# A change to a kernel

A Trainium2 kernel in raw Bass. Each change is traced through the code before it is run; then its result is given, and at the end why.

## The inputs

The reference program's inputs, by name, type and shape:

~~~text
dense_ctx: float32 [1024, 16]
ids: int32 [1024, 39]
tbl_0: float32 [12500, 16]
tbl_1: float32 [125000, 16]
tbl_2: float32 [1250, 16]
tbl_3: float32 [12500, 16]
tbl_4: float32 [12500, 16]
tbl_5: float32 [125000, 16]
tbl_6: float32 [12500, 16]
tbl_7: float32 [1250, 16]
tbl_8: float32 [1000, 16]
tbl_9: float32 [12500, 16]
tbl_10: float32 [125000, 16]
tbl_11: float32 [1250, 16]
tbl_12: float32 [12500, 16]
tbl_13: float32 [1250, 16]
tbl_14: float32 [125000, 16]
tbl_15: float32 [1000, 16]
tbl_16: float32 [12500, 16]
tbl_17: float32 [1250, 16]
tbl_18: float32 [1000, 16]
tbl_19: float32 [1000, 16]
tbl_20: float32 [1250, 16]
tbl_21: float32 [1000, 16]
tbl_22: float32 [1250, 16]
tbl_23: float32 [1000, 16]
tbl_24: float32 [125000, 16]
tbl_25: float32 [125000, 16]
tbl_26: float32 [1000, 16]
tbl_27: float32 [125000, 16]
tbl_28: float32 [125000, 16]
tbl_29: float32 [12500, 16]
tbl_30: float32 [1250, 16]
tbl_31: float32 [12500, 16]
tbl_32: float32 [1000, 16]
tbl_33: float32 [1000, 16]
tbl_34: float32 [12500, 16]
tbl_35: float32 [1250, 16]
tbl_36: float32 [125000, 16]
tbl_37: float32 [1250, 16]
tbl_38: float32 [1000, 16]
W_top1: float32 [272, 512]
b_top1: float32 [512]
W_top2: float32 [512, 256]
b_top2: float32 [256]
W_top3: float32 [256, 1]
L0_rec_W0: float32 [1521, 128]
L0_rec_W1: float32 [4992, 128]
~~~

## The kernel

This version passes the check below. Lines that stand in the diff are not repeated here, as marked.

~~~python
from contextlib import ExitStack
import numpy as np
import concourse.bass as bass
from concourse import mybir
F32 = mybir.dt.float32
F32R = mybir.dt.float32r
BF16 = mybir.dt.bfloat16
I32 = mybir.dt.int32
U32 = mybir.dt.uint32
ALU = mybir.AluOpType
ACT = mybir.ActivationFunctionType
P = 128
BATCH = 1024
NF = 39
D = 16
NO = 128
ND = 16
H1, H2 = 512, 256
STEP = 32
STEPS = BATCH // STEP
COLS = STEP * D
GROUP = 4
GROUPS = STEPS // GROUP
GB = GROUP * STEP
BLOCKS = COLS // P
STRIPS = 2
OWNERS = 4
MAIN, EXTRA = 36, 3
SLOTS = MAIN * STEP // P
# ... lines 30 to 45 stand in the diff
WT2_AT = 2 * H1
WTD_AT = WT2_AT + H1 // P * H2
WEIGHTS = WTD_AT + H1
MLP1, MLP2 = H1 // P, H2 // P
# ... lines 50 to 57 stand in the diff
    return np.eye(P, dtype=np.float32), own.reshape(P, OWNERS)
def build(nc, ids, tables, dense, w0a, w0b, w1, wt1, wt1d, wt2, wt3, b1, b2, eye_d, own_d, x_d, out):
    with ExitStack() as ctx:
        def sb(name, shape, dt=F32):
            return ctx.enter_context(nc.sbuf_tensor(name, shape, dt))
        def bank(name, *shape):
            return ctx.enter_context(nc.psum_tensor(name, [P, *shape], F32))
        def sem(name):
            return ctx.enter_context(nc.semaphore(name))
        idx = sb("idx", [P, 1 + GROUPS, GATHERS], I32)
        rows_at = sb("rows_at", [P, GROUPS, GATHERS], I32)
        own = sb("own", [P, OWNERS])
        eye = sb("eye", [P, P])
        zero = sb("zero", [STEP, D])
        ws_a = sb("ws_a", [P, CHUNKS, NO])
        ws_b = sb("ws_b", [P, CHUNKS, NO])
        ws_h = sb("ws_h", [P, CHUNKS, NO], F32R)
        ws_l = sb("ws_l", [P, CHUNKS, NO], F32R)
        w1_sb = sb("w1_sb", [P, NF, NO])
        weights = sb("weights", [P, WEIGHTS])
        wt3_sb = sb("wt3_sb", [P, MLP2])
        b1_sb = sb("b1_sb", [P, MLP1])
        b2_sb = sb("b2_sb", [P, MLP2])
        dense_sb = sb("dense_sb", [P, BATCH])
        emb = sb("emb", [P, EMBS, SLOTS, D])
# ... lines 83 to 90 stand in the diff
        prod = sb("prod", [P, 2, NM, GB])
        outs = sb("outs", [P, 2, 2 * GB])
        h1 = sb("h1", [P, MLP1, 2 * GB])
        h2 = sb("h2", [P, MLP2, 2 * GB])
        y = sb("y", [1, BATCH])
        x1_ps = bank("x1_ps", COLS)
        first_ps = bank("first_ps", COLS)
        products = [bank(f"products{i}", COLS) for i in range(RING)]
# ... lines 99 to 107 stand in the diff
            return slice(at, at + len(groups) * GB), slice(groups[0] * GB, (groups[-1] + 1) * GB)
        ids_loaded = [sem(f"ids_loaded{i}") for i in range(2)]
        ids_ready = sem("ids_ready")
        ws_loaded = sem("ws_loaded")
        consts_loaded = sem("consts_loaded")
        w1_loaded = sem("w1_loaded")
        weights_loaded = sem("weights_loaded")
        zeroed = sem("zeroed")
        zeros_written = sem("zeros_written")
        ws_ready = sem("ws_ready")
        gathered = [sem(f"gathered{i}") for i in range(EMBS)]
        extra_gathered = [sem(f"extra_gathered{i}") for i in range(2)]
        written = sem("written")
        extra_written = sem("extra_written")
        first_loaded = [sem(f"first_loaded{i}") for i in range(ZS)]
        first_ready = sem("first_ready")
        loaded = [[sem(f"loaded{i}_{j}") for j in range(len(LOADS))] for i in range(ZS)]
        made = sem("made")
        split_high = sem("split_high")
        split_low = sem("split_low")
        used = sem("used")
        x1_ready = sem("x1_ready")
        x1_turned = sem("x1_turned")
        x1t_ready = sem("x1t_ready")
        x_turned = sem("x_turned")
        xb_ready = sem("xb_ready")
        prod_done = sem("prod_done")
        prod_ready = sem("prod_ready")
        l2_done = sem("l2_done")
        outs_ready = sem("outs_ready")
        mlp_done = sem("mlp_done")
# ... lines 139 to 160 stand in the diff
            def write_extra(g):
                sp.wait_ge(extra_gathered[g % 2], 16 * EXTRA * (g // 2 + 1))
# ... lines 163 to 193 stand in the diff
            sp.dma_start(ws_a[:, :, :], w0a).then_inc(ws_loaded, 16)
            sp.dma_start(ws_b[:, :, :], w0b).then_inc(ws_loaded, 16)
            sp.dma_start(idx[:, 2:, :], ids[:, 2:, :]).then_inc(ids_loaded[1], 16)
# ... lines 197 to 226 stand in the diff
                batch = top_columns(u)[1]
                sp.wait_ge(mlp_copied, MLP * (u + 1))
                sp.dma_start(out[batch, :].rearrange("b a -> a b"), y[0:1, batch]).then_inc(stored, 16)
# ... lines 230 to 237 stand in the diff
                    pool.indirect_dma_start(
# ... lines 239 to 272 stand in the diff
                    last = nc.tensor.transpose(x1_ps[:, g * P:(g + 1) * P], x1[:, s % 2, g * P:(g + 1) * P],
                                               eye[:, :])
# ... lines 275 to 283 stand in the diff
                if half == 0:
                    pe.wait_ge(x1t_ready, s + 1)
                    pe.wait_ge(xb_ready, s + 1)
                    if s:
                        pe.wait_ge(prod_ready, 2 * s)
                else:
                    pe.wait_ge(prod_ready, 2 * s + 1)
                for i in range(2):
                    g = 2 * half + i
                    for q in range(STRIPS):
                        r = slice(64 * q, 64 * q + 64)
                        last = nc.tensor.matmul(prod_ps[:, q, i * OWNERS * NM:(i + 1) * OWNERS * NM],
                                                x1t[r, s % 2, g, :],
                                                xb[r, s % 2, g, :, :].rearrange("p b m -> p (b m)"),
                                                start=True, stop=True)
                last.then_inc(prod_done, 1)
            def layer2(g, begin, end):
                if begin == 0:
                    if g == 0:
                        pe.wait_ge(w1_loaded, 16 * W1_LOADS)
                    pe.wait_ge(prod_ready, 2 * GROUP * (g + 1))
                    if g:
                        pe.wait_ge(outs_ready, g)
                for m in range(begin, end):
                    last = nc.tensor.matmul(l2_ps[:, 0:GB], w1_sb[:, m, :], prod[:, g % 2, m, :],
                                            start=m == 0, stop=m == NF - 1)
                if end == NF:
                    last.then_inc(l2_done, 1)
            def top_layers(u, i):
                cols, batch = top_columns(u)
                n = MLP * u + i
                bank_ps = top_bank(u, i)
                if n == 0:
# ... lines 317 to 323 stand in the diff
                    pe.wait_ge(mlp_copied, n - 1)
                if i < MLP1:
                    nc.tensor.matmul(bank_ps, weights[0:ND, WTD_AT + i * P:WTD_AT + (i + 1) * P],
                                     dense_sb[0:ND, batch], start=True, stop=False)
                    for layer in range(2):
                        at = WT1_AT + layer * H1 + i * P
                        last = nc.tensor.matmul(bank_ps, weights[:, at:at + P], outs[:, layer, cols],
                                                start=False, stop=layer == 1)
                elif i < MLP1 + MLP2:
                    for j in range(MLP1):
                        at = WT2_AT + j * H2 + (i - MLP1) * P
                        last = nc.tensor.matmul(bank_ps, weights[:, at:at + P], h1[:, j, cols],
                                                start=j == 0, stop=j == MLP1 - 1)
                else:
                    for j in range(MLP2):
                        last = nc.tensor.matmul(bank_ps[0:1, :], wt3_sb[:, j:j + 1], h2[:, j, cols],
                                                start=j == 0, stop=j == MLP2 - 1)
                last.then_inc(mlp_done, 1)
# ... lines 342 to 404 stand in the diff
            def copy_x1t(s):
                act.wait_ge(x1_turned, s + 1)
                if s >= 2:
                    act.wait_ge(prod_done, 2 * (s - 1))
                nc.scalar.copy(x1t[:, s % 2, :, :].rearrange("p g n -> p (g n)"), x1_ps[:, :]
                               ).then_inc(x1t_ready, 1)
            def copy_prod(s, half):
                g = s // GROUP
                act.wait_ge(prod_done, 2 * s + half + 1)
                if s % GROUP == 0 and half == 0 and g >= 2:
                    act.wait_ge(l2_done, g - 1)
                b = s % GROUP * STEP + half * (STEP // 2)
                nc.scalar.copy(prod[:, g % 2, :, b:b + STEP // 2].rearrange("p m (q b) -> p m q b", q=STRIPS),
                               prod_ps[:, :, 0:2 * OWNERS * NM].rearrange("p q (b m) -> p m q b", m=NM)
                               ).then_inc(prod_ready, 1)
            def copy_outs(g):
                at = slice(g % 2 * GB, (g % 2 + 1) * GB)
                if g in (2, 4, 6):
                    act.wait_ge(mlp_done, MLP * (g // 2 - 1) + MLP1)
                nc.scalar.copy(outs[:, 0, at], prod[:, g % 2, NF, :])
                act.wait_ge(l2_done, g + 1)
                nc.scalar.copy(outs[:, 1, at], l2_ps[:, 0:GB]).then_inc(outs_ready, 1)
            def end_top(u, i):
                cols, batch = top_columns(u)
                n = MLP * u + i
                bank_ps = top_bank(u, i)
                act.wait_ge(mlp_done, n + 1)
                if i < MLP1:
                    last = nc.scalar.activation(h1[:, i, cols], bank_ps, ACT.Relu, bias=b1_sb[:, i:i + 1])
                elif i < MLP1 + MLP2:
                    j = i - MLP1
                    last = nc.scalar.activation(h2[:, j, cols], bank_ps, ACT.Relu, bias=b2_sb[:, j:j + 1])
                else:
# ... lines 438 to 456 stand in the diff
                if s:
                    copy_prod(s - 1, 0)
# ... lines 459 to 479 stand in the diff
            for i in range(MLP):
                end_top(4, i)
# ... lines 482 to 511 stand in the diff
                dve.wait_ge(x_turned, s + 1)
                if s >= 2:
# ... lines 514 to 520 stand in the diff
            def add_bases(begin, end):
                nc.vector.tensor_tensor(rows_at[:, begin:end, :], idx[:, 1 + begin:1 + end, :],
                                        idx[:, 0:1, :].broadcast_to([P, end - begin, GATHERS]),
                                        ALU.add).then_inc(ids_ready, 1)
            nc.vector.memset(zero[:, :], 0.0).then_inc(zeroed, 1)
            dve.wait_ge(ids_loaded[0], 16)
            add_bases(0, 1)
            dve.wait_ge(ids_loaded[1], 16)
            add_bases(1, GROUPS)
            dve.wait_ge(consts_loaded, 16 * CONSTS)
            for i in range(2):
                nc.vector.tensor_copy(xb[:, i, :, :, NF], own[:, :].unsqueeze(1).broadcast_to([P, BLOCKS, OWNERS]))
            dve.wait_ge(ws_loaded, 32)
            nc.vector.tensor_tensor(ws_a[:, :, :], ws_a[:, :, :], ws_b[:, :, :], ALU.add).then_inc(ws_ready, 1)
# ... lines 535 to 547 stand in the diff
    nc = bacc.Bacc("TRN2", target_bir_lowering=False, num_devices=1)
    arrays = {}
    def given(name, a):
        name = "in_" + name
        arrays[name] = np.ascontiguousarray(a)
        return nc.dram_tensor(name, arrays[name].shape, mybir.dt.from_np(arrays[name].dtype),
                              kind="ExternalInput").ap()
    tables = [np.asarray(inputs[f"tbl_{f}"]) for f in range(NF)]
    begins = np.cumsum([0] + [len(t) for t in tables])[:NF]
    half, block, strip, owner = np.meshgrid(range(2), range(2), range(STRIPS), range(OWNERS), indexing="ij")
    place = (16 * half + 8 * strip + 4 * block + owner).reshape(STEP)
    by_step = np.asarray(inputs["ids"]).reshape(STEPS, STEP, NF)[:, place]
    def columns(extras, mains):
        mains = mains.reshape(-1, GROUP, P, SLOTS).transpose(2, 0, 1, 3).reshape(P, -1, GROUP * SLOTS)
        return np.concatenate([extras.transpose(1, 0, 2), mains], axis=2)
    ids = columns(by_step[:, :, MAIN:].reshape(GROUPS, GB, EXTRA),
                  by_step[:, :, :MAIN].transpose(0, 2, 1).reshape(GROUPS, GROUP, MAIN, STEP))
    bases = columns(np.broadcast_to(begins[MAIN:], (1, GB, EXTRA)),
                    np.broadcast_to(begins[:MAIN, None], (1, GROUP, MAIN, STEP)))
    ids = np.concatenate([bases, ids], axis=1).astype(np.int32)
    w0 = np.asarray(inputs["L0_rec_W0"]).reshape(NF, NF, NO)
    w0a = np.zeros((P, CHUNKS, NO), np.float32)
    w0b = np.zeros((P, CHUNKS, NO), np.float32)
    for f in range(NF):
        for shift in range(CHUNKS * BANDS):
            p = (f + shift) % NM
            if p < NF and (2 * shift < NM or f < p):
                row, c = BANDS * f + shift // CHUNKS, shift % CHUNKS
                w0a[row, c] = w0[f, p]
                if p != f:
                    w0b[row, c] = w0[p, f]
    wt1 = np.asarray(inputs["W_top1"])
    eye, own = constants()
    args = [given("ids", ids), given("tables", np.concatenate(tables)),
            given("dense", np.asarray(inputs["dense_ctx"]).T),
            given("w0a", w0a), given("w0b", w0b), given("w1", inputs["L0_rec_W1"]),
            given("wt1", wt1[:2 * NO]), given("wt1d", wt1[2 * NO:]), given("wt2", inputs["W_top2"]),
            given("wt3", np.asarray(inputs["W_top3"]).reshape(H2 // P, P).T),
            given("b1", np.asarray(inputs["b_top1"]).reshape(H1 // P, P).T),
            given("b2", np.asarray(inputs["b_top2"]).reshape(H2 // P, P).T),
            given("eye", eye), given("own", own)]
    rows = nc.dram_tensor("rows", (SCRATCH, ROWS, COLS), F32, kind="Internal").ap()
    out = nc.dram_tensor("out_y", (BATCH, 1), F32, kind="ExternalOutput").ap()
    build(nc, *args, rows, out)
    r = run_bass_kernel_spmd(nc, [arrays], core_ids=[0])
    return r.results[0]["out_y"]
~~~

## The check

Each version is built for the chip and then run in the instruction-level simulator with its race detector on. The run must end, and the outputs must be finite and agree with the reference within bounds. A version can fail by a data race, a semaphore race, a deadlock, NaN or inf, wrong values, a read of memory that it has not written, or a refusal by the build. The simulator fills memory that was never written with NaN and refuses most reads of bytes that still belong to an earlier tile. The race detector takes semaphore waits and drains, with what follows from them, as order. Queue order serves between TensorE's matmuls and transposes, except in the row-tile case below; on another engine it does not order a compute instruction's write after an earlier compute instruction's read, whatever the distance. It also counts as data races, when nothing orders them, two engines on one PSUM bank and 32-partition quadrant, reads included; two matmuls from different row tiles of one tiling mode into one bank and quadrant; and two Pool instructions in which different Q7 cores both read or both write the same 16 partitions, the cores being counted from each operand's start partition. A wait on an engine's compute instruction covers its earlier compute instructions. Most reads of SBUF or PSUM bytes last written under another tensor's name are refused, padding included.

## Change 1, to the kernel above

~~~diff
--- before.py
+++ after.py
@@ -30,16 +30,13 @@
 GATHERS = EXTRA + GROUP * SLOTS
 EMBS = 6
 NM = NF + 1
-AGAIN_P = 96
-ROWS = NM + AGAIN_P * SLOTS // STEP
+ROWS = NM + MAIN
 SCRATCH = 2 * GROUP
 BANDS = 3
 CHUNKS = 7
 FIELDS = 42
 K = FIELDS * BANDS
 LOADS = ((0,), (1, 2), (3, 4), (5, 6))
-SPLIT = 7
-MULTS = SPLIT + (SPLIT < CHUNKS)
 RING = 3
 ZS = 2
 WT1_AT = 0
@@ -50,8 +47,15 @@
 MLP = MLP1 + MLP2 + 1
 L2_FIELDS = (4, 5, 4)
 L2_STEP = sum(L2_FIELDS)
-TOPS = [((0, 1), 12), ((2, 3), 20), ((4, 5), 28), ((6,), None), ((7,), None)]
-TOP_BLOCKS = (2, 2, 2, 1)
+TOPS = [((0, 1), {12: 4, 16: 3}), ((2, 3), {20: 4, 24: 3}), ((4, 5), {28: 4}), ((6,), {}), ((7,), {})]
+TOP_STEPS = [(s, u, i) for u, (_, steps) in enumerate(TOPS) for k, s in enumerate(steps)
+             for i in range(sum(list(steps.values())[:k]), sum(list(steps.values())[:k + 1]))]
+def layer2_in(s):
+    return s // GROUP - 1 if s % GROUP and s > GROUP else None
+def top_blocks(s):
+    return [(u, i) for at, u, i in TOP_STEPS if at == s]
+def top_blocks_to(s):
+    return sum(at < s for at, u, i in TOP_STEPS)
 def constants():
     own = np.zeros((STRIPS, OWNERS, D, OWNERS), np.float32)
     own[:, range(OWNERS), :, range(OWNERS)] = 1
@@ -83,8 +87,8 @@
         extra = sb("extra", [P, 2, EXTRA, D])
         first = sb("first", [P, ZS, COLS])
         z = sb("z", [P, ZS, CHUNKS, COLS])
-        high = sb("high", [P, SPLIT, COLS], F32R)
-        low = sb("low", [P, SPLIT, COLS], F32R)
+        high = sb("high", [P, CHUNKS, COLS], F32R)
+        low = sb("low", [P, CHUNKS, COLS], F32R)
         xb = sb("xb", [P, 2, BLOCKS, OWNERS, NM])
         x1 = sb("x1", [P, 2, COLS])
         x1t = sb("x1t", [P, 2, BLOCKS, NO])
@@ -99,9 +103,10 @@
         prod_ps = bank("prod_ps", STRIPS, 512)
         l2_ps = bank("l2_ps", 512)
         def product(s, c):
-            return products[((SPLIT + 1) * s + c) % RING]
+            return products[((CHUNKS + 1) * s + c) % RING]
         def top_bank(u, i):
-            return products[i % 2][:, 0:GB] if TOPS[u][1] is None else x1_ps[:, 0:2 * GB]
+            n = len(TOPS[u][0]) * GB
+            return products[i % 2][:, 0:n] if i >= sum(TOPS[u][1].values()) else l2_ps[:, 2 * GB:2 * GB + n]
         def top_columns(u):
             groups = TOPS[u][0]
             at = groups[0] % 2 * GB
@@ -139,22 +144,11 @@
         mlp_copied = sem("mlp_copied")
         stored = sem("stored")
         CONSTS = 2
-        WRITES = 2
+        W1_EARLY = 3
         W1_LOADS, W1_FIELDS = 4, 10
         WEIGHT_LOADS = 7
-        def top_blocks_to(s):
-            return max([MLP * u + sum(TOP_BLOCKS[:s - at]) for u, (_, at) in enumerate(TOPS)
-                        if at is not None and at < s], default=0)
         def load_of(c):
             return next(i for i, chunks in enumerate(LOADS) if c in chunks)
-        def layer2_in(s):
-            return s // GROUP - 1 if s % GROUP and s > GROUP else None
-        def top_blocks_in(s):
-            for u, (_, at) in enumerate(TOPS):
-                if at is not None and at <= s < at + len(TOP_BLOCKS):
-                    begin = sum(TOP_BLOCKS[:s - at])
-                    return u, range(begin, begin + TOP_BLOCKS[s - at])
-            return None, range(0)
         block = ctx.enter_context(nc.Block())
         @block.sync
         def _(sp):
@@ -163,31 +157,24 @@
                 for i in range(GROUP):
                     sp.dma_start(x_d[(GROUP * g + i) % SCRATCH, MAIN:NF, :].rearrange("k (b e) -> b k e", e=D),
                                  extra[i * STEP:(i + 1) * STEP, g % 2, :, :]).then_inc(extra_written, 16)
-            def write(s):
-                at = s % SCRATCH
-                main = emb[:, s % EMBS, :, :].rearrange("p j d -> p (j d)")
-                sp.wait_ge(gathered[s % EMBS], 16 * SLOTS * (s // EMBS + 1))
-                sp.dma_start(x_d[at, 0:MAIN, :].rearrange("f e -> (f e)").rearrange("(p e) -> p e", p=P),
-                             main).then_inc(written, 16)
-                sp.dma_start(x_d[at, NM:ROWS, :].rearrange("f e -> (f e)").rearrange("(p e) -> p e", p=AGAIN_P),
-                             main[0:AGAIN_P, :]).then_inc(written, 16)
             def rows_of(s, band, begin, count):
                 base = x_d[s % SCRATCH, begin:begin + 1, :]
                 return bass.AP(base.tensor, base.offset, [[COLS, FIELDS], [band * COLS, BANDS], [1, count * COLS]])
             def load(s):
-                sp.wait_ge(written, 16 * WRITES * (s + 1))
+                sp.wait_ge(written, 16 * (s + 1))
                 sp.wait_ge(extra_written, 16 * GROUP * (s // GROUP + 1))
                 if s == 0:
                     sp.wait_ge(zeros_written, 16 * SCRATCH)
                 if s >= ZS:
-                    sp.wait_ge(made, MULTS * (s - ZS + 1))
+                    sp.wait_ge(made, CHUNKS * (s - ZS + 1))
                     sp.wait_ge(x_turned, s - ZS + 1)
-                    if SPLIT < CHUNKS:
-                        sp.wait_ge(used, MULTS * (s - ZS + 1))
                 sp.dma_start(first[0:K, s % ZS, :], rows_of(s, 0, 0, 1)).then_inc(first_loaded[s % ZS], 16)
                 for i, chunks in enumerate(LOADS):
                     sp.dma_start(z[0:K, s % ZS, chunks[0]:chunks[-1] + 1, :].rearrange("p c e -> p (c e)"),
                                  rows_of(s, CHUNKS, chunks[0], len(chunks))).then_inc(loaded[s % ZS][i], 16)
+            def load_w1(i):
+                m = slice(i * W1_FIELDS, min((i + 1) * W1_FIELDS, NF))
+                sp.dma_start(w1_sb[:, m, :], w1.rearrange("(m n) o -> n m o", n=NO)[:, m, :]).then_inc(w1_loaded, 16)
             sp.dma_start(idx[:, 0:2, :], ids[:, 0:2, :]).then_inc(ids_loaded[0], 16)
             sp.dma_start(eye[:, :], eye_d).then_inc(consts_loaded, 16)
             sp.dma_start(own[:, :], own_d).then_inc(consts_loaded, 16)
@@ -197,30 +184,26 @@
             sp.wait_ge(zeroed, 1)
             for i in range(SCRATCH):
                 sp.dma_start(x_d[i, NF, :].rearrange("(b e) -> b e", e=D), zero[:, :]).then_inc(zeros_written, 16)
+            for i in range(W1_EARLY):
+                load_w1(i)
+            write_extra(0)
             for s in range(STEPS):
-                if s % GROUP == 0:
-                    for old in range(s - SCRATCH, s - SCRATCH + GROUP):
-                        if old >= 0:
-                            sp.wait_ge(first_loaded[old % ZS], 16 * (old // ZS + 1))
-                            for i in range(len(LOADS)):
-                                sp.wait_ge(loaded[old % ZS][i], 16 * (old // ZS + 1))
-                    write_extra(s // GROUP)
-                write(s)
                 load(s)
-                if s < W1_LOADS:
-                    m = slice(s * W1_FIELDS, min((s + 1) * W1_FIELDS, NF))
-                    sp.dma_start(w1_sb[:, m, :], w1.rearrange("(m n) o -> n m o", n=NO)[:, m, :]
-                                 ).then_inc(w1_loaded, 16)
-                if s == W1_LOADS:
+                if s % GROUP == 2 and s + 2 < STEPS:
+                    write_extra(s // GROUP + 1)
+                if s == 1:
+                    for i in range(W1_EARLY, W1_LOADS):
+                        load_w1(i)
+                if s == 4:
                     sp.dma_start(weights[:, WT1_AT:WT2_AT].rearrange("p (c h) -> p c h", h=H1),
                                  wt1.rearrange("(c p) h -> p c h", p=P)).then_inc(weights_loaded, 16)
                     sp.dma_start(b1_sb[:, :], b1).then_inc(weights_loaded, 16)
                     sp.dma_start(b2_sb[:, :], b2).then_inc(weights_loaded, 16)
-                if s == W1_LOADS + 1:
+                if s == 6:
                     sp.dma_start(weights[:, WT2_AT:WTD_AT].rearrange("p (c h) -> p c h", h=H2),
                                  wt2.rearrange("(c p) h -> p c h", p=P)).then_inc(weights_loaded, 16)
                     sp.dma_start(wt3_sb[:, :], wt3).then_inc(weights_loaded, 16)
-                if s == W1_LOADS + 2:
+                if s == 8:
                     sp.dma_start(weights[0:ND, WTD_AT:WEIGHTS], wt1d).then_inc(weights_loaded, 16)
                     sp.dma_start(dense_sb[0:ND, :], dense).then_inc(weights_loaded, 16)
             for u in range(len(TOPS)):
@@ -230,8 +213,7 @@
             sp.wait_ge(stored, 16 * len(TOPS))
         @block.gpsimd
         def _(pool):
-            for g in range(GROUPS):
-                pool.wait_ge(ids_ready, min(g + 1, 2))
+            def gather_extra(g):
                 if g >= 2:
                     pool.wait_ge(extra_written, 16 * GROUP * (g - 1))
                 for k in range(EXTRA):
@@ -239,34 +221,33 @@
                         extra[:, g % 2, k, :], None, tables,
                         bass.IndirectOffsetOnAxis(ap=rows_at[:, g, k:k + 1].bitcast(U32), axis=0),
                     ).then_inc(extra_gathered[g % 2], 16)
-                for s in range(GROUP * g, GROUP * (g + 1)):
-                    if s >= EMBS:
-                        pool.wait_ge(written, 16 * WRITES * (s - EMBS + 1))
-                    for j in range(SLOTS):
-                        at = EXTRA + s % GROUP * SLOTS + j
-                        pool.indirect_dma_start(
-                            emb[:, s % EMBS, j, :], None, tables,
-                            bass.IndirectOffsetOnAxis(ap=rows_at[:, g, at:at + 1].bitcast(U32), axis=0),
-                        ).then_inc(gathered[s % EMBS], 16)
+            def gather(s):
+                if s >= EMBS:
+                    pool.wait_ge(written, 16 * (s - EMBS + 1))
+                for j in range(SLOTS):
+                    at = EXTRA + s % GROUP * SLOTS + j
+                    pool.indirect_dma_start(
+                        emb[:, s % EMBS, j, :], None, tables,
+                        bass.IndirectOffsetOnAxis(ap=rows_at[:, s // GROUP, at:at + 1].bitcast(U32), axis=0),
+                    ).then_inc(gathered[s % EMBS], 16)
+            pool.wait_ge(ids_ready, 1)
+            gather_extra(0)
+            for s in range(STEPS):
+                if s == 2:
+                    pool.wait_ge(ids_ready, 2)
+                if s % GROUP == 2 and s + 2 < STEPS:
+                    gather_extra(s // GROUP + 1)
+                gather(s)
         @block.tensor
         def _(pe):
             def layer1(s, c):
                 if c == 0 and s:
                     pe.wait_ge(x1t_ready, s)
-                    if top_blocks_to(s):
-                        pe.wait_ge(mlp_copied, top_blocks_to(s))
-                if c < SPLIT:
-                    pe.wait_ge(split_low, SPLIT * s + c + 1)
-                    stop = c == CHUNKS - 1
-                    nc.tensor.matmul(x1_ps[:, :], ws_h[0:K, c, :], high[0:K, c, :], start=c == 0, stop=False)
-                    nc.tensor.matmul(x1_ps[:, :], ws_l[0:K, c, :], high[0:K, c, :], start=False, stop=False)
-                    last = nc.tensor.matmul(x1_ps[:, :], ws_h[0:K, c, :], low[0:K, c, :], start=False, stop=stop)
-                else:
-                    pe.wait_ge(made, MULTS * (s + 1))
-                    for i in range(SPLIT, CHUNKS):
-                        last = nc.tensor.matmul(x1_ps[:, :], ws_a[0:K, i, :], z[0:K, s % ZS, i, :],
-                                                start=False, stop=i == CHUNKS - 1)
-                last.then_inc(used, 1)
+                pe.wait_ge(split_low, CHUNKS * s + c + 1)
+                nc.tensor.matmul(x1_ps[:, :], ws_h[0:K, c, :], high[0:K, c, :], start=c == 0, stop=False)
+                nc.tensor.matmul(x1_ps[:, :], ws_l[0:K, c, :], high[0:K, c, :], start=False, stop=False)
+                nc.tensor.matmul(x1_ps[:, :], ws_h[0:K, c, :], low[0:K, c, :], start=False, stop=c == CHUNKS - 1
+                                 ).then_inc(used, 1)
             def turn_x1(s):
                 pe.wait_ge(x1_ready, s + 1)
                 for g in range(BLOCKS):
@@ -275,9 +256,9 @@
                 last.then_inc(x1_turned, 1)
             def turn_x(s):
                 pe.wait_ge(first_ready, s + 1)
-                pe.wait_ge(split_low, SPLIT * s + SPLIT - RING + 1)
+                pe.wait_ge(split_low, CHUNKS * s + CHUNKS - RING + 1)
                 for g in range(BLOCKS):
-                    last = nc.tensor.transpose(product(s, SPLIT)[:, g * K:(g + 1) * K], first[0:K, s % ZS, g * P:(g + 1) * P],
+                    last = nc.tensor.transpose(product(s, CHUNKS)[:, g * K:(g + 1) * K], first[0:K, s % ZS, g * P:(g + 1) * P],
                                                eye[0:K, 0:K])
                 last.then_inc(x_turned, 1)
             def multiply_layers(s, half):
@@ -317,7 +298,7 @@
                     pe.wait_ge(weights_loaded, 16 * WEIGHT_LOADS)
                 if i == 0:
                     pe.wait_ge(outs_ready, TOPS[u][0][-1] + 1)
-                if TOPS[u][1] is not None or i in (0, MLP1, MLP - 1):
+                if i < sum(TOPS[u][1].values()) or i in (0, MLP1, MLP - 1):
                     if n:
                         pe.wait_ge(mlp_copied, n)
                 else:
@@ -342,63 +323,79 @@
             def fill(s, i):
                 if layer2_in(s) is not None:
                     at = L2_STEP * (s % GROUP - 1) + sum(L2_FIELDS[:i])
+                    if at == 0 and top_blocks_to(s):
+                        pe.wait_ge(mlp_copied, top_blocks_to(s))
                     layer2(layer2_in(s), at, at + L2_FIELDS[i])
+                elif s < 2 * GROUP:
+                    keep_busy(5)
             def fill_top(s, i):
-                u, blocks = top_blocks_in(s)
+                blocks = top_blocks(s)
                 if i < len(blocks):
-                    pe.wait_ge(x1t_ready, s + 1)
-                    top_layers(u, blocks[i])
+                    top_layers(*blocks[i])
+            def keep_busy(n):
+                for i in range(n):
+                    nc.tensor.matmul(l2_ps[:, 0:P], eye[:, :], eye[:, :], start=True, stop=True)
             pe.wait_ge(consts_loaded, 16 * CONSTS)
-            for i in range(96):
-                nc.tensor.matmul(x1_ps[:, 0:P], eye[:, :], eye[:, :], start=True, stop=True)
+            keep_busy(96)
             pe.wait_ge(ws_ready, 3)
             for s in range(STEPS):
-                for c in range(MULTS):
-                    if c == min(SPLIT - 2, MULTS - 2):
+                for c in range(CHUNKS):
+                    layer1(s, c)
+                    if c in (1, 4):
+                        fill_top(s, c // 4)
+                    if c == CHUNKS - RING:
                         turn_x(s)
-                    layer1(s, c)
                 if s:
                     multiply_layers(s - 1, 0)
                 fill(s, 0)
                 turn_x1(s)
                 fill(s, 1)
-                fill_top(s, 0)
+                fill_top(s, 2)
                 if s:
                     multiply_layers(s - 1, 1)
-                fill_top(s, 1)
                 fill(s, 2)
+                fill_top(s, 3)
             end = STEPS - 1
             pe.wait_ge(xb_ready, STEPS)
-            pe.wait_ge(split_low, SPLIT * STEPS)
-            top_layers(3, 0)
+            top_layers(2, 4)
             multiply_layers(end, 0)
-            top_layers(3, 1)
+            top_layers(2, 5)
+            top_layers(2, 6)
             multiply_layers(end, 1)
+            for i in range(2):
+                top_layers(3, i)
+            layer2(GROUPS - 1, 0, 6)
             top_layers(3, 2)
-            layer2(GROUPS - 1, 0, 6)
+            layer2(GROUPS - 1, 6, 13)
             top_layers(3, 3)
-            layer2(GROUPS - 1, 6, 17)
+            layer2(GROUPS - 1, 13, 21)
             top_layers(3, 4)
-            layer2(GROUPS - 1, 17, 28)
+            layer2(GROUPS - 1, 21, 30)
             top_layers(3, 5)
-            layer2(GROUPS - 1, 28, NF)
+            layer2(GROUPS - 1, 30, NF)
             top_layers(3, 6)
             for i in range(MLP):
                 top_layers(4, i)
         @block.scalar
         def _(act):
+            def write(s):
+                entries = emb[:, s % EMBS, :, :].rearrange("p j d -> p (j d)")
+                base = x_d[s % SCRATCH, 0:1, :]
+                twice = bass.AP(base.tensor, base.offset, [[SLOTS * D, P], [NM * COLS, 2], [1, SLOTS * D]])
+                act.wait_ge(gathered[s % EMBS], 16 * SLOTS * (s // EMBS + 1))
+                nc.scalar.dma_start(twice, entries.unsqueeze(1).broadcast_to([P, 2, SLOTS * D])).then_inc(written, 16)
             def copy_first(s):
                 act.wait_ge(first_loaded[s % ZS], 16 * (s // ZS + 1))
                 if s:
-                    act.wait_ge(made, MULTS * s)
+                    act.wait_ge(made, CHUNKS * s)
                 nc.scalar.copy(first_ps[0:K, :], first[0:K, s % ZS, :]).then_inc(first_ready, 1)
             def round_high(s, c):
-                act.wait_ge(made, MULTS * s + c + 1)
-                if s:
-                    act.wait_ge(used, MULTS * (s - 1) + c + 1)
+                act.wait_ge(made, CHUNKS * s + c + 1)
+                if s:
+                    act.wait_ge(used, CHUNKS * (s - 1) + c + 1)
                 nc.scalar.copy(high[0:K, c, :], product(s, c)[0:K, :]).then_inc(split_high, 1)
             def copy_x1(s):
-                act.wait_ge(used, MULTS * (s + 1))
+                act.wait_ge(used, CHUNKS * (s + 1))
                 if s >= 2:
                     act.wait_ge(x1_turned, s - 1)
                 nc.scalar.copy(x1[:, s % 2, :], x1_ps[:, :]).then_inc(x1_ready, 1)
@@ -438,19 +435,24 @@
                     last = nc.scalar.copy(y[0:1, batch], bank_ps[0:1, :])
                 last.then_inc(mlp_copied, 1)
             def end_fill_top(s, i):
-                u, blocks = top_blocks_in(s)
+                blocks = top_blocks(s)
                 if i < len(blocks):
-                    end_top(u, blocks[i])
+                    end_top(*blocks[i])
             act.wait_ge(ws_ready, 1)
             nc.scalar.copy(ws_h[:, :, :], ws_a[:, :, :]).then_inc(ws_ready, 1)
             def prepare(s, c):
-                if s < STEPS and c < SPLIT:
+                if s < STEPS:
                     if c == 0:
                         copy_first(s)
                     round_high(s, c)
-            for c in range(SPLIT):
+            write(0)
+            for c in range(CHUNKS):
+                if c == 3:
+                    write(1)
                 prepare(0, c)
             for s in range(STEPS):
+                end_fill_top(s, 0)
+                end_fill_top(s, 1)
                 prepare(s + 1, 0)
                 copy_x1(s)
                 prepare(s + 1, 1)
@@ -459,21 +461,24 @@
                 prepare(s + 1, 2)
                 copy_x1t(s)
                 prepare(s + 1, 3)
-                end_fill_top(s, 0)
+                end_fill_top(s, 2)
                 if s:
                     copy_prod(s - 1, 1)
+                if s + 2 < STEPS:
+                    write(s + 2)
                 prepare(s + 1, 4)
-                end_fill_top(s, 1)
+                if layer2_in(s) is not None and s % GROUP == GROUP - 1:
+                    copy_outs(layer2_in(s))
+                end_fill_top(s, 3)
                 prepare(s + 1, 5)
                 prepare(s + 1, 6)
-                if layer2_in(s) is not None and s % GROUP == GROUP - 1:
-                    copy_outs(layer2_in(s))
             end = STEPS - 1
-            end_top(3, 0)
+            end_top(2, 4)
             copy_prod(end, 0)
-            end_top(3, 1)
+            end_top(2, 5)
+            end_top(2, 6)
             copy_prod(end, 1)
-            for i in range(2, MLP - 1):
+            for i in range(MLP - 1):
                 end_top(3, i)
             copy_outs(GROUPS - 1)
             end_top(3, MLP - 1)
@@ -482,30 +487,23 @@
         @block.vector
         def _(dve):
             def place_free(s, c):
-                old_s, old_c = divmod((SPLIT + 1) * s + c - RING, SPLIT + 1)
+                old_s, old_c = divmod((CHUNKS + 1) * s + c - RING, CHUNKS + 1)
                 if old_s >= 0:
-                    if old_c < SPLIT:
-                        dve.wait_ge(split_low, SPLIT * old_s + old_c + 1)
+                    if old_c < CHUNKS:
+                        dve.wait_ge(split_low, CHUNKS * old_s + old_c + 1)
                     else:
                         dve.wait_ge(xb_ready, old_s + 1)
             def multiply_fields(s, c):
                 if c == 0:
                     dve.wait_ge(first_ready, s + 1)
-                if c < SPLIT:
-                    dve.wait_ge(loaded[s % ZS][load_of(c)], 16 * (s // ZS + 1))
-                    place_free(s, c)
-                    nc.vector.tensor_tensor(product(s, c)[0:K, :], z[0:K, s % ZS, c, :], first_ps[0:K, :],
-                                            ALU.mult).then_inc(made, 1)
-                else:
-                    for i in range(load_of(SPLIT), len(LOADS)):
-                        dve.wait_ge(loaded[s % ZS][i], 16 * (s // ZS + 1))
-                    full = z[0:K, s % ZS, SPLIT:CHUNKS, :]
-                    nc.vector.tensor_tensor(full, full, first_ps[0:K, :].unsqueeze(1).broadcast_to(
-                        [K, CHUNKS - SPLIT, COLS]), ALU.mult).then_inc(made, 1)
+                dve.wait_ge(loaded[s % ZS][load_of(c)], 16 * (s // ZS + 1))
+                place_free(s, c)
+                nc.vector.tensor_tensor(product(s, c)[0:K, :], z[0:K, s % ZS, c, :], first_ps[0:K, :],
+                                        ALU.mult).then_inc(made, 1)
             def take_low(s, c):
-                dve.wait_ge(split_high, SPLIT * s + c + 1)
-                if s:
-                    dve.wait_ge(used, MULTS * (s - 1) + c + 1)
+                dve.wait_ge(split_high, CHUNKS * s + c + 1)
+                if s:
+                    dve.wait_ge(used, CHUNKS * (s - 1) + c + 1)
                 nc.vector.tensor_tensor(low[0:K, c, :], product(s, c)[0:K, :], high[0:K, c, :],
                                         ALU.subtract).then_inc(split_low, 1)
             def spread_x(s):
@@ -514,7 +512,7 @@
                     dve.wait_ge(prod_done, 2 * (s - 1))
                 nc.vector.tensor_tensor(
                     xb[:, s % 2, :, :, 0:NF],
-                    product(s, SPLIT)[:, 0:BLOCKS * K].rearrange("p (g f q) -> p g f q", f=FIELDS, q=BANDS)[:, :, 0:NF, 0].unsqueeze(2).broadcast_to(
+                    product(s, CHUNKS)[:, 0:BLOCKS * K].rearrange("p (g f q) -> p g f q", f=FIELDS, q=BANDS)[:, :, 0:NF, 0].unsqueeze(2).broadcast_to(
                         [P, BLOCKS, OWNERS, NF]),
                     own[:, :].unsqueeze(1).unsqueeze(3).broadcast_to([P, BLOCKS, OWNERS, NF]),
                     ALU.mult).then_inc(xb_ready, 1)
@@ -535,13 +533,15 @@
             dve.wait_ge(ws_ready, 2)
             nc.vector.tensor_tensor(ws_l[:, :, :], ws_a[:, :, :], ws_h[:, :, :], ALU.subtract).then_inc(ws_ready, 1)
             for s in range(STEPS):
-                for c in range(MULTS):
+                for c in range(CHUNKS):
                     multiply_fields(s, c)
+                    if c == 1 and s:
+                        spread_x(s - 1)
                     if c >= 2:
                         take_low(s, c - 2)
-                for c in range(MULTS - 2, SPLIT):
-                    take_low(s, c)
-                spread_x(s)
+                take_low(s, CHUNKS - 2)
+                take_low(s, CHUNKS - 1)
+            spread_x(STEPS - 1)
 def kernel(**inputs):
     import concourse.bacc as bacc
     from concourse.bass_utils import run_bass_kernel_spmd
~~~

### Trace

1. Hunks in order.
- Constants: `ROWS` becomes 76; `SPLIT`/`MULTS` go; `TOPS` now maps steps to block counts; `top_blocks`, `layer2_in` move out.
- `high`/`low`: shape [P, 7, COLS], unchanged in size.
- `product`, `top_bank`: the in-loop top blocks move from `x1_ps` to `l2_ps` columns 256 up; the late ones use `products`.
- Sync: `write` leaves, the block of waits on old loads goes, `load` waits `written` 16 per step, `write_extra` is issued ahead, weight loads are rescheduled.
- Pool: `gather_extra` and `gather` are split, with `written` 16 per step.
- Tensor: `layer1` loses the `mlp_copied` wait; turn_x still comes after c=4; `fill_top` has four places; `keep_busy` writes `l2_ps`; new tail.
- Scalar: `write(s)` becomes one broadcast DMA on this queue; `copy_outs` moves ahead of `prepare(s+1, 5)`; new tail.
- Vector: `spread_x(s-1)` moves into step s after c=1.

2. Shape of the merged write. SLOTS = 36*32/128 = 9, so a partition holds 144 floats, and 128*144 = 18432 = 36*512. The destination pattern `[[SLOTS * D, P], [NM * COLS, 2], [1, SLOTS * D]]` fills rows 0..35 and 40..75, which fits ROWS = 76. Rows 36..38 come from `extra`, row 39 from `zero`. The farthest load row is 41 + 2*7 + 6 = 61, so every row read is written. The source repeats through a zero step; the Trainium skill's DMA page allows a repeating source, and the destination names each element once.

3. Can `written` be met by a mixture of two writes? `write(0)` is followed by `copy_first(0)`, which waits `first_loaded[0]`, and `load(0)` waits `written` 16; only then comes `write(1)`. In step s, `prepare(s+1, 0)` needs load(s+1), hence `written` 16*(s+2), before `write(s + 2)`. One write is in flight at a time, so the counts are clean.

4. The removed waits protected the DRAM scratch slots. `write(s + 2)` reuses the slot of step s-6. The Scalar queue has by then passed `copy_x1(s)`, with `used` at 7*(s+1), and those matmuls needed `split_low`, which the Vector engine reached after all `loaded` waits for step s. `write_extra(g+1)` at s = 4g+2 reuses slots of steps 4g-4..4g-1; `load(4g+2)` has waited `made` 7*(4g+1) and `x_turned` 4g+1. Both are covered. `extra_written` for group g is complete before group g+1 is issued, because load(4g) waited for it. `emb` reuse waits `written` 16*(s-5). These close.

5. Product ring and the later `spread_x`. Place 8s+7 takes the bank of place 8s+4, and turn_x waits `split_low` 7s+5. Its next user is place 8s+10, that is (s+1, 2), which waits `xb_ready` s+1. The Vector engine runs `spread_x(s)` in step s+1 after c=1 and before c=2, so it does not wait there for a later instruction of its own. It needs `x_turned` s+1, given after c=4 of TensorE step s, and `prod_done` 2(s-1), given in TensorE step s-1. Steps 0, 1 and 31 (the last via `spread_x(STEPS - 1)`) follow the same way.

6. Is there a cycle between Scalar and TensorE? In step 12, the first `end_fill_top` waits a block placed after `layer1(12, 1)`, whose `split_high` was given in Scalar step 11. The second stands after c=4, likewise ready. `copy_prod(11, 0)` lets half 1 go on; the block in place 2 precedes it on TensorE, and Scalar ends it before `copy_prod(11, 1)`. At step 15, layer2 ends at 26+13 = 39 in `fill(15, 2)`, and `copy_outs(2)` waits `l2_done` 3. No cycle appears.

7. The bank `l2_ps` now has layer2 in columns 0:128 and top blocks in 256:512. Can a top `start=True` clear an open layer2 group? Top steps are 12, 16, 20, 24, 28; layer2 runs at s%4 = 1, 2, 3 and is closed by `fill(s, 2)` of s%4 = 3. Its first fill waits `mlp_copied` for all top blocks so far: 4 at step 13, 7 at step 17. `keep_busy` in the fills runs at s = 0..4, before any layer2. Accumulation is intact.

8. The other direction: does every top write to `l2_ps` come after `copy_outs` has read that bank? At step 12, block (0,0) waits `outs_ready` 2, given by `copy_outs(1)` in Scalar step 11. Closed. At steps 20 and 28, i is again 0, with `outs_ready` 4 and 6, given in steps 19 and 27. Closed.

9. At step 16 the blocks are (0,4), (0,5), (0,6). For (0,4), n = 4 and i is not 0, so the wait is only `pe.wait_ge(mlp_copied, n)` with 4, met in step 12. The pending reader is `copy_outs(2)`: `nc.scalar.copy(outs[:, 1, at], l2_ps[:, 0:GB])` in Scalar step 15, after `prepare(16, 4)`. What else has TensorE learned from Scalar before `fill_top(16, 0)`?
- `x1t_ready` 16: `copy_x1t(15)`, earlier than `prepare(16, 3)`.
- `split_low` 7*16+2 = 114: `take_low(16, 1)`, needing `split_high` 114 from `prepare(16, 1)`; the Vector work before it, multiply (16,3), needs place (16,0) and loads only.
- `prod_ready` of step 15 is waited on only later, and its copies also precede `copy_outs(2)`.
None of these is issued on Scalar at or after `copy_outs(2)`. The next `outs_ready` wait on TensorE is at layer2 of step 17.

10. So TensorE's write of `l2_ps[:, 256:512]` for (0,4) and Scalar's read of `l2_ps[:, 0:128]` for `copy_outs(2)` are unordered. The columns differ, but the Trainium skill's PSUM page says a collision goes by bank and 32-partition quadrant, whatever the address. Scalar's wait on `l2_done` 3 orders only TensorE's instructions up to the last layer2 matmul of step 15. Step 24 repeats this: (1,4) waits `mlp_copied` 11 while `copy_outs(4)` of step 23 has no closing wait. The removed `layer1` wait did not cover it either.

11. Tail: block (2,4) uses `products[0]`, after `split_low` of all chunks of step 31 and `xb_ready` 32; layer2(7) waits `outs_ready` 7. Reuse of `outs` for g = 2, 4, 6 waits `mlp_done` 4, 11, 18, given at steps 12, 20, 28. Nothing there fails.

12. Weighing: values, counts and liveness hold on the printed lines. The missing order at steps 16 and 24 exists on every schedule as a matter of waits, so the race detector is expected to report a bank conflict on `l2_ps` first, at step 16.

Verdict before the run: it fails with a data race (chance of passing: 8 in 100).

### Result

The version failed with a data race.

~~~text
PsumBankConflict: PSUM bank conflict (core 0): Activation READ(l2_ps) and the earlier PE WRITE(l2_ps) both use PSUM bank 7, partitions 0-31, and nothing orders them: the earlier instruction is PE instruction #894 and engine Activation is only synchronized with PE instructions through #884.
Prior Instruction I-2533 :  PE Matmult out=[dt.float32@l2_ps_set+256:[[512, 128], [1, 256]]] in=[dt.float32@h1_set+768:[[1024, 128], [1, 256]], dt.float32@weights_set+1792:[[2560, 128], [1, 128]]] start_tensor_calc=False stop_tensor_calc=True tile_size=(128, 128) tile_position=(0, 0)  update:S[mlp_done]++1
Current Instruction I-4312 : ACT TensorCopy wait:S[l2_done]>=3 out=[dt.float32@outs_set+256:[[512, 128], [1, 128]]] in=[dt.float32@l2_ps_set:[[512, 128], [1, 128]]]  update:S[outs_ready]++1
~~~

## Trying a fix

Steps 9 and 10 found it. PE #894 is block (0,4)'s last matmul: `weights` offset 1792 is 1024 + 3*256. Activation's `l2_done` 3 is `copy_outs(2)`, ordered only through #884. Blocks at steps 16 and 24 need `outs_ready` 3 and 5; `fill_top` serves both.

~~~diff
--- before.py
+++ after.py
@@ -332,4 +332,5 @@
                 blocks = top_blocks(s)
                 if i < len(blocks):
+                    pe.wait_ge(outs_ready, s // GROUP - 1)
                     top_layers(*blocks[i])
             def keep_busy(n):
~~~

The waits are 2, 3, 4, 5, 6 at steps 12 to 28, so every top write to `l2_ps` follows the last `copy_outs`. At step 16 `copy_outs(2)` needs `l2_done` 3 from step 15, `mlp_done` 4 from step 12, and rounding that asks nothing of later TensorE work; no cycle appears. Counts and space are unchanged. A second fault beyond step 16, above all in the reordered tail, is the remaining risk. Chance of passing: 88 in 100.

The patched version passed the check.

The run confirms that waiting for `outs_ready` 3 before block (0, 4) cures the race. It passed with the waits at steps 16 and 24 patched together, so block (1, 4) was not tested alone, and the patched version was not run on a chip. The repeated waits at steps 12, 20 and 28 add no order, because block 0 there already waits for the same count. What is given up is the overlap of `copy_outs` with blocks (0, 4) and (1, 4) and with the TensorE work queued directly behind them.

## Why change 1 failed

The deciding rule stands in the check and on the Trainium skill's PSUM page: two engines on one bank and quadrant conflict, whatever the columns. By that page a real overlap on the chip raises `PSUM_COLLISION` and mostly corrupts the read; this kernel was not run on a chip. Before the change separate banks protected the pair: the in-loop top blocks wrote `x1_ps`, while `copy_outs` read `l2_ps`.

The trace in hindsight. Steps 9 and 10 decided it, and the message confirms their pair, with step 16 first.

Step 9 has a false aside: of `prod_ready` for step 15 it says "its copies also precede `copy_outs(2)`". `copy_prod(15, 0)` and `copy_prod(15, 1)` stand in Scalar step 16, after `copy_outs(2)` of step 15. The conclusion holds, because TensorE waits for `prod_ready` 31 only after `fill_top(16, 0)`.

The second fault named in step 10, block (1, 4) against `copy_outs(4)`, has no run of its own. The patched version does not have it, since it waits for `outs_ready` 5 there. That version's pass supports the conclusions of steps 2 to 8 and 11.

To carry over. When matmul outputs move into a PSUM bank that another engine also reads or writes in the same 32-partition quadrant, even at other columns, check for every block, not just the first of a group, that waits order it before or after each of those accesses. Where the access comes first, a TensorE wait on its own increment serves, and so does a wait on the increment of a later compute instruction of that engine or on anything that follows from one.
